# A change to a kernel

A Trainium2 kernel in raw Bass. Each change is traced through the code before it is run; then its result is given, and at the end why.

## The inputs

From the reference program:

~~~python
kernel_name = 'mk_seq_preln_d2_jaxref_r4_e1b466'
~~~

The reference program's inputs, by name, type and shape:

~~~text
L0_attn_x: float32 [1, 2048, 512]
L0_attn_W_xproj: float32 [96, 512]
L0_attn_W_dt: float32 [512, 64]
L0_attn_b_dt: float32 [512]
L0_attn_A_log: float32 [512, 16]
L0_attn_D_param: float32 [512]
L0_ffn_SU_ug: float32 [512]
L0_ffn_SU_dp: float32 [2048]
L0_ffn_Wscale_ug: float32 [4096]
L0_ffn_Wscale_dp: float32 [512]
L0_ffn_W_up: float32 [2048, 512]
L0_ffn_W_gate: float32 [2048, 512]
L0_ffn_W_down: float32 [512, 2048]
L1_attn_W_in: float32 [2048, 512]
L1_attn_conv_w: float32 [1024, 1024]
L1_attn_W_x: float32 [160, 1024]
L1_attn_W_dt: float32 [1024, 128]
L1_attn_b_dt: float32 [1024]
L1_attn_D: float32 [1024]
L1_attn_W_out: float32 [512, 1024]
L1_ffn_gate_w: float32 [64, 512]
L1_ffn_wg: float32 [64, 512, 192]
L1_ffn_wu: float32 [64, 512, 192]
L1_ffn_wd: float32 [64, 192, 512]
~~~

## The kernel

This version passes the check below. Parts that the changes do not touch are left out, as marked.

~~~python
import numpy as np
T, D = 2048, 512
P = 128
CH = 512
NCH = T // CH
TT = CH // P
KT = D // P
NS = 16
R = 64
F0 = 2048
M0 = F0 // P
HALF = M0 // 2
I1 = 1024
M1 = I1 // P
E, TOPK, CAP, FE = 64, 8, 128, 192
# ... lines 16 to 23 left out
HALVES = [(kind, c, part) for c in range(NCH) for kind, part in (("ffn", 0), ("ffn", 1), ("mixer", 0))]
# ... lines 25 to 32 left out
def build(nc, a):
# ... lines 34 to 40 left out
    sem = lambda n: top.enter_context(nc.semaphore(n))
    def wait(eng, s, v):
        if not (isinstance(v, int) and v <= 0):
            eng.wait_ge(s, v)
    def sb(ctx, name, shape, dt=fp32):
        return ctx.enter_context(nc.sbuf_tensor(name, shape, dt))
# ... lines 47 to 49 left out
    class Norm:
        def __init__(self, n, ctx):
# ... lines 52 to 57 left out
            self.xT = sem(n + "_xT")
            self.lo = sem(n + "_lo")
            self.st6 = sb(ctx, n + "_st6", [P, TT, 6])
# ... lines 61 to 66 stand in the diff
        ident = sb(small, "ident", [P, P])
        neghalf = sb(small, "neghalf", [P, TT])
        eps = sb(small, "eps", [P, TT])
        bank = [top.enter_context(nc.psum_tensor(f"bank{i}", [P, 512], fp32)) for i in range(8)]
        def norm_rstd(pool, n, c):
            pool.wait_ge(S_const, 1)
            pool.wait_ge(n.mv, c + 1)
# ... lines 74 to 82 stand in the diff
            xall = sb(A, "xall", [P, NCH, TT, D])
            wxp = sb(A, "wxp", [P, KT, P])
            wdt = sb(A, "wdt", [R, D])
# ... lines 86 to 93 left out
            cs = sb(A, "cs", [P, M2])
            state = sb(A, "state", [P, KT, NS])
            xnt = sb(A, "xnt", [P, 2, D])
# ... lines 97 to 102 stand in the diff
                raw_u = sb(prep_only, "raw_u", [P, 2, 4, 512])
                raw_d = sb(prep_only, "raw_d", [P, 2, M0 * P])
                wsdp = sb(prep_only, "wsdp", [P, D])
# ... lines 106 to 108 left out
            xn2T = sb(A, "xn2T", [P, 2, KT, CH], f32r)
# ... lines 110 to 116 left out
            xT = sb(A, "xT", [P, 2, KT, CH], f32r)
            y = [sb(A, f"y{i}", [P, KT, CH]) for i in range(2)]
            dl = [sb(A, f"dl{i}", [P, KT, CH]) for i in range(2)]
            u = sb(A, "u", [P, KT, CH])
            bx = sb(A, "bx", [P, KT, CH])
            hc = sb(A, "hc", [P, KT, CH])
            with ExitStack() as softplus_only:
                spr = sb(softplus_only, "spr", [P, KT, CH])
                spc = sb(softplus_only, "spc", [P, 2, CH])
            gate = sb(A, "gate", [P, KT, E])
            before_f = sb(A, "before_f", [P, P])
            before = sb(A, "before", [P, P], bf16)
            ones = sb(A, "ones", [P, P], bf16)
            chosen_sum = sb(A, "chosen_sum", [P, E], bf16)
            first_slot = sb(A, "first_slot", [P, E])
# ... lines 132 to 139 left out
            PB, PC, dA, PF = bank[0], bank[1], bank[2:4], bank[4:8]
            HB = bank[0:4]
# ... lines 142 to 144 left out
            S_bf = sem("butterfly"); S_sel = sem("selectors")
            S_su = [sem(f"up_stored{i}") for i in range(4)]; S_sd = [sem(f"down_stored{i}") for i in range(2)]
            S_wx = sem("winx_in"); S_cv = sem("conv_in"); S_pr = [sem("plain_in0"), sem("plain_in1")]
            S_fm = sem("fold_mm"); S_mh = sem("mixer_hi"); S_fl = sem("fold_lo"); S_wl = sem("plain_lo")
            S_ms = [sem("mixer_stored0"), sem("mixer_stored1")]
            S_ring = [sem(f"ring_in{i}") for i in range(RING)]; S_dk = sem("down_block_used")
# ... lines 151 to 157 stand in the diff
            S_g = sem("gate_mm"); S_up = sem("up_mm"); S_th = sem("tanh_done"); S_hg = sem("half_gated")
            S_gt = sem("gated"); S_ah = sem("gated_hi"); S_al = sem("gated_lo")
            S_dm = sem("down_mm"); S_de = sem("down_added"); S_x3 = sem("x3_stored")
# ... lines 161 to 164 left out
            HEAD = 5
            SPAN = 4 * NS
            state_at = lambda c, n, m: HEAD + SPAN * c + 4 * n + m
            DRAIN = HEAD + SPAN * NCH
# ... lines 169 to 182 left out
                spread(quanta[first:first + 2 * PER], range(state_at(c, 5, 0), state_at(c, 14, 1)))
# ... lines 184 to 211 stand in the diff
            LAST = route_at[-1] + 10
            def returned(what, c, i):
                if what == "yT":
                    return S_x1, TT * c + i + 1
                if what == "ffn_T":
                    return n2.lo, TT * c + i + 1
                if what == "mixer_T":
                    return n3.lo, TT * c + i + 1
                if what == "scan_T":
                    return n1.xT, TT * c + i + 1
                if what == "xdbl":
                    return S_h2, c + 1
                return S_rel, KT * c + i + 1
# ... lines 225 to 233 left out
            def tile_of(h, j):
                kind, _, part = HALVES[h]
# ... lines 236 to 239 left out
            def before_half(h):
                kind, c, part = HALVES[h]
# ... lines 242 to 244 left out
            with nc.Block() as block:
                @block.sync
                def _(sp):
# ... lines 248 to 254 left out
                    def load_raw(kind, g):
                        if kind == "d":
                            src = a["wdT"].rearrange("(m p) h -> p m h", p=P)[:, :, P * g:P * g + P]
                            sp.dma_start(rawd.rearrange("p (m h) -> p m h", m=M0), src).then_inc(S_rawd, 16)
                        else:
                            src = a["wgT" if g < 4 else "wuT"].rearrange("(k p) i -> p k i", p=P)[:, :, 512 * (g % 4):512 * (g % 4) + 512]
                            sp.dma_start(raw_u[:, g % 2], src).then_inc(S_raw[g % 2], 16)
                    def store_prep(i, m):
                        g = group_of[i]
                        sp.wait_ge(S_pl, 4 * i + m + 1)
                        if kinds[i] == "u":
                            for part in range(2):
                                dst = gate_up[g // 4, 4 * (g % 4):4 * (g % 4) + 4, :, m, part, :].rearrange("t p c -> p t c")
# ... lines 268 to 359 left out
                    for pos in range(LAST):
# ... lines 361 to 374 left out
                                fill_slots(4 * n, 4)
                        if pos == state_at(3, 0, 0):
                            for c in range(NCH):
                                zero_rows(c)
                        if pos == state_at(3, 8, 0):
                            sp.wait_ge(S_u, NCH)
                            for dst, src in ((gate[:, :, :], a["gateT"].rearrange("(k p) e -> p k e", p=P)), (before_f[:, :], a["before"]),
                                             (first_slot[:, :], a["first_slot"]), (number[:, :], a["number"])):
                                sp.dma_start(dst, src).then_inc(S_sm, 16)
                    sp.wait_ge(S_x3, 16 * NCH)
                    sp.wait_ge(S_fill, 16 * (2 + E // 4 + NCH))
                @block.tensor
                def _(pe):
                    def transposes(n, i, t, b, src):
                        pe.wait_ge(n.xn, i + 1)
                        for k in range(KT):
                            last = nc.tensor.transpose(b[:, k * P:(k + 1) * P], src[:, k * P:(k + 1) * P], ident[:, :])
                        last.then_inc(n.tp, 1)
# ... lines 393 to 396 left out
                    def quantum(h, kind, j):
                        kind_of_half, c, part = HALVES[h]
# ... lines 399 to 460 left out
                    def side(pos):
                        if pos in prep_at:
                            prep(*prep_at[pos])
                        if pos in fold_at:
                            fold(*fold_at[pos])
# ... lines 466 to 479 stand in the diff
                    def y_transposes(c, t, b):
                        pe.wait_ge(S_ya, NS * (c + 1))
                        for k in range(KT):
                            last = nc.tensor.transpose(b[:, k * P:(k + 1) * P], y[c % 2][:, k, t * P:(t + 1) * P], ident[:, :])
                        last.then_inc(S_yT, 1)
                    def xdbl(c, b):
                        pe.wait_ge(n1.xT, TT * c + TT)
                        for k in range(KT):
                            last = nc.tensor.matmul(b[:, :], wxp[:, k, :], y[c % 2][:, k, :], start=(k == 0), stop=(k == KT - 1))
                        last.then_inc(S_xd, 1)
# ... lines 490 to 515 stand in the diff
                        side(1)
                        xdbl(0, HB[0])
                        side(2)
                        for k in range(KT):
                            dt(0, k, HB[(k + 1) % 4])
                        side(3)
                        side(4)
                        pe.wait_ge(S_rel, TT)
# ... lines 524 to 546 stand in the diff
                        else:
                            pe.wait_ge(n4.xT, i)
                        transposes(n4, i, i % TT, HB[0], row[:, i % 2, 0:D])
# ... lines 550 to 590 left out
                def _(act):
# ... lines 592 to 616 left out
                    def side(pos):
# ... lines 618 to 631 left out
                    def evac(n, i, t, b, dst):
                        act.wait_ge(n.tp, i + 1)
                        nc.scalar.activation(dst[:, :, t * P:(t + 1) * P], b[:, :].rearrange("p (k q) -> p k q", k=KT),
                                             ACT.Copy).then_inc(n.xT, 1)
                    def split_x(c, b):
                        act.wait_ge(S_xd, c + 1)
                        nc.scalar.activation(dtr, b[0:R, :], ACT.Copy)
                        nc.scalar.activation(xdr[c % 2][:, :], b[:, :], ACT.Copy).then_inc(S_hi, 1)
                    def softplus_exp(c, k, b):
                        act.wait_ge(S_dt, KT * c + k + 1)
                        nc.scalar.activation(dl[c % 2][:, k, :], b[:, :], ACT.Abs, bias=b_dt[:, k:k + 1]).then_inc(S_abs, 1)
# ... lines 643 to 648 stand in the diff
                        nc.scalar.activation(dl[c % 2][:, :, :], dl[c % 2][:, :, :], ACT.Ln, bias=1.0).then_inc(S_ln, 1)
                    def y_init(c):
                        act.wait_ge(S_u, c + 1)
                        for k in range(KT):
                            last = nc.scalar.activation(y[c % 2][:, k, :], y[c % 2][:, k, :], ACT.Copy, scale=dpar[:, k:k + 1])
                        last.then_inc(S_yi, 1)
                    def decay(c, n, k):
                        i = KT * (NS * c + n) + k
# ... lines 657 to 679 stand in the diff
                        for k in range(KT):
                            softplus_exp(0, k, HB[(k + 1) % 4])
# ... lines 682 to 684 left out
                        y_init(0)
                        decay(0, 0, 0)
                        decay(0, 0, 1)
# ... lines 688 to 702 stand in the diff
                                decay(c, n + 1, 0)
                                decay(c, n + 1, 1)
                            elif c + 1 < NCH:
                                decay(c + 1, 0, 0)
# ... lines 707 to 712 stand in the diff
                    def route_T(i):
                        act.wait_ge(n4.tp, i + 1)
                        wait(act, S_lg, i)
                        nc.scalar.activation(x4T[:, :, :], HB[0][:, :].rearrange("p (k q) -> p k q", k=KT), ACT.Copy).then_inc(n4.xT, 1)
                    act.wait_ge(S_w, 16 * 10)
                    nc.scalar.activation(an[:, :, :], an[:, :, :], ACT.Exp).then_inc(S_an, 1)
# ... lines 719 to 729 stand in the diff
                        for c, t in mixer_T_in_drain:
                            if mixer_T_in_drain[c, t] == pos:
                                evac(n3, TT * c + t, t, HB[t], operand(half_of["mixer", c, 0])[:, 0])
# ... lines 733 to 739 left out
                def _(dve):
                    def stats(n, t, src):
                        nc.vector.bn_stats(n.st6[:, t, :], src[:, t, :]).then_inc(n.bn, 1)
                    def aggregate(n, c):
                        dve.wait_ge(S_const, 1)
                        dve.wait_ge(n.bn, TT * (c + 1))
# ... lines 746 to 756 stand in the diff
                        nc.vector.tensor_tensor(dst[:, 1, :, tok], b[:, :].rearrange("p (k q) -> p k q", k=KT),
                                                dst[:, 0, :, tok].bitcast(fp32), ALU.subtract).then_inc(n.lo, 1)
# ... lines 759 to 795 left out
                    def side(pos):
                        if pos - 1 in prep_at:
                            prep_lo(*prep_at[pos - 1])
                        if pos - 1 in fold_at:
                            fold_lo(*fold_at[pos - 1])
                        for h, kind, j in quanta_at.get(pos - 1, ()):
                            if kind == "up":
                                gated(h, j)
                            elif (kind, j) == ("down", HALF - 1):
                                down_added(h)
# ... lines 806 to 815 stand in the diff
                        nc.vector.tensor_tensor(u[:, :, :], dl[c % 2][:, :, :], y[c % 2][:, :, :], ALU.mult).then_inc(S_u, 1)
                    def x1_added(c, t, b):
                        dve.wait_ge(S_yT, TT * c + t + 1)
# ... lines 819 to 836 stand in the diff
                            stats(n3, t, xall[:, m])
                        aggregate(n3, m)
                    def scan_stats(c):
                        dve.wait_ge(S_x[c], 16)
                        for t in range(TT):
# ... lines 842 to 879 stand in the diff
                    def states(c):
                        for n in range(NS):
                            i = NS * c + n
                            dve.wait_ge(S_bb, i + 1)
                            wait(dve, S_sv, i)
                            wait(dve, S_cm, i)
# ... lines 886 to 892 stand in the diff
                            def scan(k):
                                dve.wait_ge(S_dA, KT * i + k + 1)
                                wait(dve, S_sv, NS * (c - 1) + n + 1)
                                nc.vector.tensor_tensor_scan(bx[:, k, :], dA[k % 2][:, :], bx[:, k, :], state[:, k, n:n + 1],
# ... lines 897 to 903 stand in the diff
                            scan(3)
                            side(state_at(c, n, 2))
                            norms(c, n, 2)
# ... lines 907 to 916 left out
                    def route(i, part):
# ... lines 918 to 920 left out
                        def after(s):
                            dve.wait_ge(S_const, 1)
                            dve.wait_ge(S_r, RS * i + s)
# ... lines 924 to 930 stand in the diff
                            nc.vector.reduce_max(rc[:, 0:1], HB[2][:, 0:E], AX.X).then_inc(S_r, 1)
                            after(1)
                            nc.vector.tensor_scalar(rc[:, 1:2], rc[:, 0:1], -1.0, None, ALU.mult).then_inc(S_r, 1)
# ... lines 934 to 950 left out
                        else:
# ... lines 952 to 964 left out
                            nc.vector.tensor_scalar(top8[:, 2, :], top8[:, 1, :], 0.0, FAR, ALU.is_equal, ALU.mult).then_inc(S_r, 1)
                            after(16)
                            nc.vector.scalar_tensor_tensor(out=idx[:, i % 2, :], in0=top8[:, 1, :], scalar=-1.0, in1=top8[:, 2, :],
# ... lines 968 to 973 stand in the diff
                    dve.wait_ge(S_an, 1)
                    nc.vector.tensor_scalar(an[:, :, :], an[:, :, :], -1.0, None, ALU.mult).then_inc(S_an, 1)
                    nc.vector.tensor_scalar(gsh[:, 0:M0], wsg, 0.5 / D ** 0.5, None, ALU.mult).then_inc(S_cs, 1)
# ... lines 977 to 980 left out
                    nc.vector.tensor_scalar(cs[:, 0:M0], cs[:, 0:M0], 0.5 / (D * F0 ** 0.5), None, ALU.mult).then_inc(S_cs, 1)
                    nc.vector.tensor_scalar(cs[:, M0:M2], cs[:, M0:M2], 0.5, None, ALU.mult).then_inc(S_cs, 1)
                    dve.wait_ge(S_st0, 1)
                    first_head()
                    for c in range(NCH):
                        states(c)
                    dve.wait_ge(S_sm, 16 * 4)
                    nc.vector.memset(ones[:, :], 1.0)
                    nc.vector.memset(chosen_sum[:, :], 0.0)
                    nc.vector.tensor_copy(before[:, :], before_f[:, :]).then_inc(S_bt, 1)
                    for pos in range(DRAIN, LAST):
                        side(pos)
# ... lines 993 to 1001 stand in the diff
                        if pos == DRAIN + 4:
# ... lines 1003 to 1012 stand in the diff
# ... lines 1013 to 1027 left out
                def _(pool):
                    def add(c, n):
# ... lines 1030 to 1041 left out
                    def side(pos):
                        for h, kind, j in quanta_at.get(pos - 2, ()):
                            if kind == "up":
                                gated_lo(h, j)
                    def butterfly(g, part):
# ... lines 1047 to 1067 left out
                    def correction(c, k):
                        pool.wait_ge(S_rs, KT * c + k + 1)
                        pool.wait_ge(S_rel, KT * c + k + 1)
                        nc.gpsimd.tensor_tensor(spc[:, k % 2, :], dl[c % 2][:, k, :], spc[:, k % 2, :], ALU.subtract).then_inc(S_co, 1)
                        pool.wait_ge(S_co, KT * c + k + 1)
                        nc.gpsimd.tensor_tensor(spr[:, k, :], spr[:, k, :], spc[:, k % 2, :], ALU.add).then_inc(S_sp, 1)
                    def softplus_sum(c):
                        pool.wait_ge(S_ln, c + 1)
                        pool.wait_ge(S_sp, KT * (c + 1))
                        nc.gpsimd.tensor_tensor(dl[c % 2][:, :, :], dl[c % 2][:, :, :], spr[:, :, :], ALU.add).then_inc(S_dl, 1)
                    def states(c):
                        for n in range(NS):
                            for m in range(4):
# ... lines 1081 to 1083 left out
                                if c >= 1 and (n, m) == (2, 2):
                                    norm_rstd(pool, n2, c - 1)
# ... lines 1086 to 1101 stand in the diff
                        nc.gpsimd.indirect_dma_start(a["slots"][:, :], bass.IndirectOffsetOnAxis(idx[:, i % 2, k:k + 1], 0),
                                                     row[:, i % 2, :], None, bounds_check=E * P - 1, oob_is_err=False).then_inc(S_sct[i % 2], 16)
                    norm_rstd(pool, n1, 0)
# ... lines 1105 to 1113 stand in the diff
                        side(pos)
                        if pos == DRAIN + 5:
# ... lines 1116 to 1337 left out
~~~

## The check

Each version is built for the chip and then run in the instruction-level simulator with its race detector on. The run must end, and the outputs must be finite and agree with the reference within bounds. A version can fail by a data race, a semaphore race, a deadlock, NaN or inf, wrong values, a read of memory that it has not written, or a refusal by the build. The simulator fills memory that was never written with NaN and refuses most reads of bytes that still belong to an earlier tile.

## Change 1, to the kernel above

~~~diff
--- before.py
+++ after.py
@@ -61,6 +61,10 @@
             self.mvt = sb(ctx, n + "_mvt", [P, TT, 2])
             self.vet = sb(ctx, n + "_vet", [P, TT])
             self.rst = sb(ctx, n + "_rst", [P, TT])
+            self.ngt = sb(ctx, n + "_ngt", [P, TT])
+            self.nbt = sb(ctx, n + "_nbt", [P, TT])
+            self.ng = sem(n + "_ng")
+            self.nb = sem(n + "_nb")
     with top:
         S_const = sem("constants_ready")
         small = top.enter_context(ExitStack())
@@ -74,9 +78,9 @@
             nc.gpsimd.tensor_tensor(n.vet[:, :], n.mvt[:, :, 1], eps[:, :], ALU.add).then_inc(n.ve, 1)
             pool.wait_ge(n.ve, c + 1)
             nc.gpsimd.tensor_tensor(n.rst[:, :], n.vet[:, :], neghalf[:, :], ALU.pow).then_inc(n.rs, 1)
-        def normalize(n, t, dst, src):
-            return nc.vector.tensor_scalar(dst, src[:, t, :], n.mvt[:, t, 0:1], n.rst[:, t:t + 1],
-                                           ALU.subtract, ALU.mult).then_inc(n.xn, 1)
+            pool.wait_ge(n.rs, c + 1)
+            pool.wait_ge(n.ng, c + 1)
+            nc.gpsimd.tensor_tensor(n.nbt[:, :], n.ngt[:, :], n.rst[:, :], ALU.mult).then_inc(n.nb, 1)
         A = ExitStack()
         with A:
             n1, n2, n3, n4 = (Norm(n, A) for n in ("n1", "n2", "n3", "n4"))
@@ -97,6 +101,8 @@
             dtr = xnt[0:R, 0, :]
             xdr = [sb(A, f"xdr{i}", [P, CH], f32r) for i in range(2)]
             th = sb(A, "th", [P, 2, CH])
+            one = sb(A, "one", [P, 1])
+            minus_one = sb(A, "minus_one", [P, 1])
             with ExitStack() as prep_only:
                 staged_u = sb(prep_only, "staged_u", [P, 2, 4, 512], f32r)
                 staged_d = sb(prep_only, "staged_d", [P, 2, 2, 512], f32r)
@@ -151,7 +157,7 @@
             S_an = sem("decay_rates"); S_cs = sem("scales_ready"); S_st0 = sem("state_zeroed")
             S_xd = sem("xdbl_mm"); S_hi = sem("xdbl_hi"); S_h2 = sem("xdbl_split"); S_dt = sem("dt_mm")
             S_abs = sem("sp_abs"); S_exp = sem("sp_exp"); S_ln = sem("sp_ln"); S_rel = sem("sp_relu")
-            S_sp = sem("sp_corrected"); S_rs = sem("sp_rounded"); S_co = sem("sp_rest"); S_dl = sem("delta_ready"); S_u = sem("u_ready"); S_yi = sem("y_init")
+            S_sp = sem("sp_corrected"); S_ro = sem("sp_one_added"); S_rs = sem("sp_rounded"); S_co = sem("sp_rest"); S_dl = sem("delta_ready"); S_u = sem("u_ready"); S_yi = sem("y_init")
             S_bb = sem("b_bcast"); S_cb = sem("c_bcast"); S_dA = sem("dA_ready"); S_bm = sem("bx_made")
             S_sc = sem("scanned"); S_sv = sem("state_saved"); S_cm = sem("h_weighted"); S_ya = sem("y_added")
             S_yT = sem("y_transposed"); S_x1 = sem("x1_made")
@@ -184,28 +190,29 @@
             spread(quanta[-4 * PER:-PER], range(DRAIN + 2, DRAIN + 2 + 3 * PER))
             spread(quanta[-PER:], range(DRAIN + 6 + 3 * PER, DRAIN + 6 + 4 * PER))
             END = DRAIN + 6 + 4 * PER
-            kinds = ["u", "u", "d"] * 4
+            kinds = [w for w in "duuuduuuduud"]
             group_of = [kinds[:i].count(kinds[i]) for i in range(len(kinds))]
             prep_places = list(range(1, HEAD)) + [state_at(0, n, m) for n in range(11) for m in range(4)]
             prep_at = {place: (i // 4, i % 4) for i, place in enumerate(prep_places)}
             fold_at = {state_at(0, 12 + m, 1): (0, m) for m in range(KT)} | {state_at(1, 1 + m, 1): (1, m) for m in range(KT)}
             FOLDS, PLAINS = 2 * KT, 2 * M1
             plain_at = {state_at(1, 5, 1) + 3 * i // 2: i for i in range(PLAINS)}
-            borrow_at = {}
+            borrowed_b, borrowed_c = {}, {}
             for c in range(NCH):
                 for t in range(TT):
+                    bank_of = borrowed_b if t % 2 else borrowed_c
                     if c >= 1:
-                        borrow_at[state_at(c, 1 + t // 2, t % 2)] = ("yT", c - 1, t)
-                        borrow_at[state_at(c, 3 + t // 2, t % 2)] = ("ffn_T", c - 1, t)
+                        bank_of[c, 1 + t // 2] = ("yT", c - 1, t)
+                        bank_of[c, 3 + t // 2] = ("ffn_T", c - 1, t)
                         if t < 2:
-                            borrow_at[state_at(c, 15, t)] = ("mixer_T", c - 1, t)
+                            bank_of[c, 15] = ("mixer_T", c - 1, t)
                     if c >= 2 and t >= 2:
-                        borrow_at[state_at(c, 0, t - 2)] = ("mixer_T", c - 2, t)
+                        bank_of[c, 0] = ("mixer_T", c - 2, t)
                     if c + 1 < NCH:
-                        borrow_at[state_at(c, 5 + t // 2, t % 2)] = ("scan_T", c + 1, t)
-                        borrow_at[state_at(c, 9 + t, 0)] = ("dt", c + 1, t)
+                        bank_of[c, 5 + t // 2] = ("scan_T", c + 1, t)
+                        bank_of[c, 9 + t // 2] = ("dt", c + 1, t)
                 if c + 1 < NCH:
-                    borrow_at[state_at(c, 7, 0)] = ("xdbl", c + 1, 0)
+                    borrowed_c[c, 7] = ("xdbl", c + 1, 0)
             mixer_T_in_drain = {(2, 2): DRAIN, (2, 3): DRAIN + 1, (3, 0): DRAIN + 4 + 3 * PER, (3, 1): DRAIN + 4 + 3 * PER,
                                 (3, 2): DRAIN + 5 + 3 * PER, (3, 3): DRAIN + 5 + 3 * PER}
             route_at = [DRAIN + 12 + 5 * i for i in range(12)] + [END + 1 + 3 * i for i in range(4)]
@@ -466,14 +473,16 @@
                         for q in quanta_at.get(pos, ()):
                             quantum(*q)
                     def bcast_b(c, n):
+                        if n and (c, n - 1) in borrowed_b:
+                            pe.wait_ge(*returned(*borrowed_b[c, n - 1]))
+                        if n == 0 and (c - 1, NS - 1) in borrowed_b:
+                            pe.wait_ge(*returned(*borrowed_b[c - 1, NS - 1]))
                         wait(pe, S_bm, NS * c + n)
                         nc.tensor.matmul(PB[:, :], sel[:, n:n + 1].to_broadcast([P, P]), xdr[c % 2][:, :],
                                          start=True, stop=True).then_inc(S_bb, 1)
                     def bcast_c(c, n):
-                        for m in (1, 0):
-                            if state_at(c, n, m) in borrow_at:
-                                pe.wait_ge(*returned(*borrow_at[state_at(c, n, m)]))
-                                break
+                        if (c, n) in borrowed_c:
+                            pe.wait_ge(*returned(*borrowed_c[c, n]))
                         wait(pe, S_cm, NS * c + n)
                         nc.tensor.matmul(PC[:, :], sel[:, NS + n:NS + n + 1].to_broadcast([P, P]), xdr[c % 2][:, :],
                                          start=True, stop=True).then_inc(S_cb, 1)
@@ -490,26 +499,27 @@
                     def dt(c, k, b):
                         pe.wait_ge(S_h2, c + 1)
                         nc.tensor.matmul(b[:, :], wdt[:, k * P:(k + 1) * P], dtr, start=True, stop=True).then_inc(S_dt, 1)
-                    def borrowed(c, n, m):
-                        if state_at(c, n, m) not in borrow_at:
-                            return
-                        what, b, i = borrow_at[state_at(c, n, m)]
-                        if m and state_at(c, n, 0) in borrow_at:
-                            pe.wait_ge(*returned(*borrow_at[state_at(c, n, 0)]))
-                        else:
-                            wait(pe, S_cm, NS * c + n)
-                        if what == "yT":
-                            y_transposes(b, i, PC)
-                        elif what == "ffn_T":
-                            transposes(n2, TT * b + i, i, PC, xnt[:, i % 2, :])
-                        elif what == "mixer_T":
-                            transposes(n3, TT * b + i, i, PC, xnt[:, i % 2, :])
-                        elif what == "scan_T":
-                            transposes(n1, TT * b + i, i, PC, xnt[:, i % 2, :])
-                        elif what == "xdbl":
-                            xdbl(b, PC)
-                        else:
-                            dt(b, i, PC)
+                    def borrowed(c, n):
+                        for b, lent in ((PC, borrowed_c), (PB, borrowed_b)):
+                            if (c, n) not in lent:
+                                continue
+                            what, of, i = lent[c, n]
+                            if b is PC:
+                                wait(pe, S_cm, NS * c + n)
+                            else:
+                                pe.wait_ge(S_bm, NS * c + n + 1)
+                            if what == "yT":
+                                y_transposes(of, i, b)
+                            elif what == "ffn_T":
+                                transposes(n2, TT * of + i, i, b, xnt[:, i % 2, :])
+                            elif what == "mixer_T":
+                                transposes(n3, TT * of + i, i, b, spr[:, i, :])
+                            elif what == "scan_T":
+                                transposes(n1, TT * of + i, i, b, xnt[:, i % 2, :])
+                            elif what == "xdbl":
+                                xdbl(of, b)
+                            else:
+                                dt(of, i, b)
                     def first_head():
                         for t in range(TT):
                             transposes(n1, t, t, HB[t], xnt[:, t % 2, :])
@@ -524,23 +534,25 @@
                         bcast_b(0, 0)
                     def states(c):
                         for n in range(NS):
-                            borrowed(c, n, 0)
                             side(state_at(c, n, 0))
-                            borrowed(c, n, 1)
+                            borrowed(c, n)
+                            if (c, n) not in borrowed_c:
+                                bcast_c(c, n)
                             side(state_at(c, n, 1))
-                            bcast_c(c, n)
+                            side(state_at(c, n, 2))
+                            if (c, n) in borrowed_c:
+                                bcast_c(c, n)
                             if n + 1 < NS:
                                 bcast_b(c, n + 1)
                             elif c + 1 < NCH:
                                 bcast_b(c + 1, 0)
-                            side(state_at(c, n, 2))
                             side(state_at(c, n, 3))
                     def mixer_T(c, t):
                         if c == 2:
                             pe.wait_ge(S_cm, NS * NCH)
                         else:
                             pe.wait_ge(S_r, RS * 3 * TT)
-                        transposes(n3, TT * c + t, t, HB[t], xnt[:, t % 2, :])
+                        transposes(n3, TT * c + t, t, HB[t], spr[:, t, :])
                     def route_T(i):
                         if i == 0:
                             pe.wait_ge(n2.lo, TT * NCH)
@@ -643,6 +655,12 @@
                         nc.scalar.activation(spr[:, k, :], b[:, :], ACT.Relu, bias=b_dt[:, k:k + 1]).then_inc(S_rel, 1)
                         act.wait_ge(S_abs, KT * c + k + 1)
                         nc.scalar.activation(dl[c % 2][:, k, :], dl[c % 2][:, k, :], ACT.Exp, scale=-1.0).then_inc(S_exp, 1)
+                    def rounded_sum(c, k):
+                        act.wait_ge(S_exp, KT * c + k + 1)
+                        wait(act, S_sp, KT * c + k - 1)
+                        nc.scalar.activation(spc[:, k % 2, :], dl[c % 2][:, k, :], ACT.Identity, bias=one[:, 0:1]).then_inc(S_ro, 1)
+                        act.wait_ge(S_ro, KT * c + k + 1)
+                        nc.scalar.activation(spc[:, k % 2, :], spc[:, k % 2, :], ACT.Identity, bias=minus_one[:, 0:1]).then_inc(S_rs, 1)
                     def softplus_ln(c):
                         act.wait_ge(S_exp, KT * (c + 1))
                         act.wait_ge(S_sp, KT * (c + 1))
@@ -657,23 +675,46 @@
                         act.wait_ge(S_dl, c + 1)
                         wait(act, S_sc, i - 1)
                         nc.scalar.activation(dA[k % 2][:, :], dl[c % 2][:, k, :], ACT.Exp, scale=an[:, k, n:n + 1]).then_inc(S_dA, 1)
-                    def borrowed(pos):
-                        if pos not in borrow_at:
-                            return
-                        what, c, i = borrow_at[pos]
-                        if what == "ffn_T":
-                            evac(n2, TT * c + i, i, PC, xn2T[:, 0])
-                        elif what == "mixer_T":
-                            evac(n3, TT * c + i, i, PC, xT[:, 0])
-                        elif what == "scan_T":
-                            evac(n1, TT * c + i, i, PC, y[c % 2])
-                        elif what == "xdbl":
-                            split_x(c, PC)
-                        elif what == "dt":
-                            softplus_exp(c, i, PC)
+                    def borrowed(c, n):
+                        for b, lent in ((PC, borrowed_c), (PB, borrowed_b)):
+                            if (c, n) not in lent:
+                                continue
+                            what, of, i = lent[c, n]
+                            if what == "ffn_T":
+                                evac(n2, TT * of + i, i, b, xn2T[:, 0])
+                            elif what == "mixer_T":
+                                evac(n3, TT * of + i, i, b, xT[:, 0])
+                            elif what == "scan_T":
+                                evac(n1, TT * of + i, i, b, y[of % 2])
+                            elif what == "xdbl":
+                                split_x(of, b)
+                            elif what == "dt":
+                                softplus_exp(of, i, b)
+                    def normed(n, c, t, dst):
+                        act.wait_ge(n.nb, c + 1)
+                        nc.scalar.activation(dst, xall[:, c, t, :], ACT.Identity, bias=n.nbt[:, t:t + 1],
+                                             scale=n.rst[:, t:t + 1]).then_inc(n.xn, 1)
+                    def norms(c, n, m):
+                        if c >= 1:
+                            if (n, m) in ((2, 3), (3, 2)):
+                                for t in ((0, 1) if n == 2 else (2, 3)):
+                                    wait(act, n2.tp, TT * (c - 1) + t - 1 if n == 3 else 0)
+                                    normed(n2, c - 1, t, xnt[:, t % 2, :])
+                            if (n, m) == (14, 3):
+                                for t in range(TT):
+                                    normed(n3, c - 1, t, spr[:, t, :])
+                        if c + 1 < NCH and (n, m) in ((4, 3), (5, 2)):
+                            for t in ((0, 1) if n == 4 else (2, 3)):
+                                wait(act, n2.tp, TT * c)
+                                wait(act, n1.tp, TT * (c + 1) + t - 1 if n == 5 else 0)
+                                normed(n1, c + 1, t, xnt[:, t % 2, :])
                     def first_head():
                         for t in range(TT):
-                            evac(n1, t, t, HB[t], y[0])
+                            wait(act, n1.tp, t - 1)
+                            normed(n1, 0, t, xnt[:, t % 2, :])
+                            if t >= 1:
+                                evac(n1, t - 1, t - 1, HB[t - 1], y[0])
+                        evac(n1, TT - 1, TT - 1, HB[TT - 1], y[0])
                         side(1)
                         split_x(0, HB[0])
                         side(2)
@@ -688,15 +729,20 @@
                     def states(c):
                         for n in range(NS):
                             i = NS * c + n
-                            borrowed(state_at(c, n, 0))
                             side(state_at(c, n, 0))
                             decay(c, n, 2)
                             decay(c, n, 3)
-                            borrowed(state_at(c, n, 1))
+                            norms(c, n, 0)
+                            borrowed(c, n)
                             side(state_at(c, n, 1))
-                            if n == 13 and c + 1 < NCH:
+                            norms(c, n, 1)
+                            if n in (9, 10) and c + 1 < NCH:
+                                rounded_sum(c + 1, 2 * n - 18)
+                                rounded_sum(c + 1, 2 * n - 17)
+                            if n == 12 and c + 1 < NCH:
                                 softplus_ln(c + 1)
                             side(state_at(c, n, 2))
+                            norms(c, n, 2)
                             act.wait_ge(S_sc, KT * (i + 1))
                             nc.scalar.activation(state[:, :, n:n + 1], bx[:, :, CH - 1:CH], ACT.Copy).then_inc(S_sv, 1)
                             if n + 1 < NS:
@@ -707,6 +753,7 @@
                                 decay(c + 1, 0, 1)
                                 y_init(c + 1)
                             side(state_at(c, n, 3))
+                            norms(c, n, 3)
                     def route_exp(i):
                         act.wait_ge(S_r, RS * i + 2)
                         nc.scalar.activation(rt[:, 0, :], HB[2][:, 0:E], ACT.Exp, bias=rc[:, 1:2], accum_out=rc[:, 2:3]).then_inc(S_ex, 1)
@@ -719,11 +766,19 @@
                     nc.scalar.activation(sel[:, :], self32[:, :], ACT.Copy).then_inc(S_sel, 1)
                     act.wait_ge(S_an, 2)
                     act.wait_ge(S_cs, 5)
+                    act.wait_ge(S_const, 1)
                     first_head()
                     for c in range(NCH):
                         states(c)
                     for pos in range(DRAIN, LAST):
                         side(pos)
+                        if pos in (DRAIN + 6, DRAIN + 8):
+                            for t in range(pos - DRAIN - 6, pos - DRAIN - 4):
+                                wait(act, n2.tp, TT * (NCH - 1) + t - 1 if t >= 2 else 0)
+                                normed(n2, NCH - 1, t, xnt[:, t % 2, :])
+                        if pos == mixer_T_in_drain[3, 0] - 1:
+                            for t in range(TT):
+                                normed(n3, NCH - 1, t, spr[:, t, :])
                         if pos in (DRAIN + 7, DRAIN + 9):
                             for t in range(pos - DRAIN - 7, pos - DRAIN - 5):
                                 evac(n2, TT * (NCH - 1) + t, t, HB[t], xn2T[:, 0])
@@ -746,11 +801,8 @@
                         for t in range(TT):
                             last = nc.vector.bn_aggr(n.mvt[:, t, :], n.st6[:, t, :])
                         last.then_inc(n.mv, 1)
-                    def normed(n, c, t, src):
-                        dve.wait_ge(n.rs, c + 1)
-                        if t >= 2:
-                            dve.wait_ge(n.tp, TT * c + t - 1)
-                        normalize(n, t, xnt[:, t % 2, :], src)
+                        dve.wait_ge(n.mv, c + 1)
+                        nc.vector.tensor_scalar(n.ngt[:, :], n.mvt[:, :, 0], -1.0, None, ALU.mult).then_inc(n.ng, 1)
                     def split_lo(n, i, t, b, dst):
                         dve.wait_ge(n.xT, i + 1)
                         tok = slice(t * P, (t + 1) * P)
@@ -806,10 +858,19 @@
                     def split_x_lo(c, b):
                         dve.wait_ge(S_hi, c + 1)
                         nc.vector.tensor_tensor(xdr[c % 2][96:P, :], b[96:P, :], xdr[c % 2][96:P, :].bitcast(fp32), ALU.subtract).then_inc(S_h2, 1)
-                    def rounded_sum(c, k):
-                        dve.wait_ge(S_exp, KT * c + k + 1)
-                        wait(dve, S_sp, KT * c + k - 1)
-                        nc.vector.tensor_scalar(spc[:, k % 2, :], dl[c % 2][:, k, :], 1.0, 1.0, ALU.add, ALU.subtract).then_inc(S_rs, 1)
+                    def first_softplus():
+                        for k in range(KT):
+                            dve.wait_ge(S_exp, k + 1)
+                            dve.wait_ge(S_rel, k + 1)
+                            wait(dve, S_sp, k - 1)
+                            nc.vector.tensor_scalar(spc[:, k % 2, :], dl[0][:, k, :], 1.0, 1.0, ALU.add, ALU.subtract).then_inc(S_rs, 1)
+                            dve.wait_ge(S_rs, k + 1)
+                            nc.vector.tensor_tensor(spc[:, k % 2, :], dl[0][:, k, :], spc[:, k % 2, :], ALU.subtract).then_inc(S_co, 1)
+                            dve.wait_ge(S_co, k + 1)
+                            nc.vector.tensor_tensor(spr[:, k, :], spr[:, k, :], spc[:, k % 2, :], ALU.add).then_inc(S_sp, 1)
+                        dve.wait_ge(S_ln, 1)
+                        dve.wait_ge(S_sp, KT)
+                        nc.vector.tensor_tensor(dl[0][:, :, :], dl[0][:, :, :], spr[:, :, :], ALU.add).then_inc(S_dl, 1)
                     def delta_x(c):
                         dve.wait_ge(S_dl, c + 1)
                         dve.wait_ge(n1.xT, TT * (c + 1))
@@ -819,18 +880,19 @@
                         nc.vector.tensor_tensor(xall[:, c, t, :], xall[:, c, t, :], b[:, :], ALU.add).then_inc(S_x1, 1)
                         dve.wait_ge(S_x1, TT * c + t + 1)
                         stats(n2, t, xall[:, c])
-                    def borrowed(pos):
-                        if pos not in borrow_at:
-                            return
-                        what, c, i = borrow_at[pos]
-                        if what == "yT":
-                            x1_added(c, i, PC)
-                        elif what == "ffn_T":
-                            split_lo(n2, TT * c + i, i, PC, xn2T)
-                        elif what == "mixer_T":
-                            split_lo(n3, TT * c + i, i, PC, xT)
-                        elif what == "xdbl":
-                            split_x_lo(c, PC)
+                    def borrowed(c, n):
+                        for b, lent in ((PC, borrowed_c), (PB, borrowed_b)):
+                            if (c, n) not in lent:
+                                continue
+                            what, of, i = lent[c, n]
+                            if what == "yT":
+                                x1_added(of, i, b)
+                            elif what == "ffn_T":
+                                split_lo(n2, TT * of + i, i, b, xn2T)
+                            elif what == "mixer_T":
+                                split_lo(n3, TT * of + i, i, b, xT)
+                            elif what == "xdbl":
+                                split_x_lo(of, b)
                     def mixer_stats(m):
                         dve.wait_ge(S_de, TT * (half_of["ffn", m, 1] + 1))
                         for t in range(TT):
@@ -842,38 +904,18 @@
                             stats(n1, t, xall[:, c])
                         aggregate(n1, c)
                     def norms(c, n, m):
-                        if c >= 1:
-                            if (n, m) == (2, 1):
-                                aggregate(n2, c - 1)
-                            if (n, m) in ((2, 3), (3, 2)):
-                                for t in ((0, 1) if n == 2 else (2, 3)):
-                                    wait(dve, n3.tp, TT * (c - 1))
-                                    normed(n2, c - 1, t, xall[:, c - 1])
-                            if (n, m) == (14, 1):
-                                mixer_stats(c - 1)
-                            if n + 1 == NS and m >= 2 or (n, m) == (14, 3):
-                                for t in ((0, 1) if n == 14 else (m,)):
-                                    dve.wait_ge(S_dt, KT * min(c + 2, NCH))
-                                    dve.wait_ge(n2.tp, TT * c)
-                                    normed(n3, c - 1, t, xall[:, c - 1])
-                        if c + 1 < NCH:
-                            if (n, m) == (3, 3):
-                                scan_stats(c + 1)
-                            if (n, m) in ((4, 3), (5, 2)):
-                                for t in ((0, 1) if n == 4 else (2, 3)):
-                                    wait(dve, n2.tp, TT * c)
-                                    normed(n1, c + 1, t, xall[:, c + 1])
-                            if 9 <= n < 9 + KT and m == 2:
-                                rounded_sum(c + 1, n - 9)
+                        if c >= 1 and (n, m) == (2, 1):
+                            aggregate(n2, c - 1)
+                        if c >= 1 and (n, m) == (14, 1):
+                            mixer_stats(c - 1)
+                        if c + 1 < NCH and (n, m) == (3, 3):
+                            scan_stats(c + 1)
                     def first_head():
                         scan_stats(0)
-                        for t in range(TT):
-                            normed(n1, 0, t, xall[:, 0])
                         side(1)
                         split_x_lo(0, HB[0])
                         side(2)
-                        for k in range(KT):
-                            rounded_sum(0, k)
+                        first_softplus()
                         side(3)
                         side(4)
                         delta_x(0)
@@ -886,7 +928,6 @@
                             dve.wait_ge(S_u, c + 1)
                             nc.vector.tensor_tensor(bx[:, :, :], u[:, :, :], PB[:, :].unsqueeze(1).to_broadcast([P, KT, CH]),
                                                     ALU.mult).then_inc(S_bm, 1)
-                            borrowed(state_at(c, n, 0))
                             side(state_at(c, n, 0))
                             norms(c, n, 0)
                             dve.wait_ge(S_bm, i + 1)
@@ -897,7 +938,7 @@
                                                              ALU.mult, ALU.add).then_inc(S_sc, 1)
                             scan(0)
                             scan(1)
-                            borrowed(state_at(c, n, 1))
+                            borrowed(c, n)
                             side(state_at(c, n, 1))
                             norms(c, n, 1)
                             scan(2)
@@ -924,7 +965,8 @@
                         if part == 0:
                             wait(dve, S_sct[i % 2], 16 * TOPK * (i // 2))
                             dve.wait_ge(n4.rs, i + 1)
-                            normalize(n4, t, r[:, 0:D], xall[:, c])
+                            nc.vector.tensor_scalar(r[:, 0:D], xall[:, c, t, :], n4.mvt[:, t, 0:1], n4.rst[:, t:t + 1],
+                                                    ALU.subtract, ALU.mult).then_inc(n4.xn, 1)
                         elif part == 1:
                             nc.vector.tensor_copy(r[:, ROW - 1:ROW], number[:, :])
                             dve.wait_ge(S_lg, i + 1)
@@ -968,6 +1010,8 @@
                                                            op0=ALU.add, op1=ALU.add).then_inc(S_r, 1)
                     nc.vector.memset(state[:, :, :], 0.0).then_inc(S_st0, 1)
                     nc.vector.memset(eps[:, :], EPS)
+                    nc.vector.memset(one[:, :], 1.0)
+                    nc.vector.memset(minus_one[:, :], -1.0)
                     nc.vector.memset(gsh[:, M0:M2], 0.5)
                     nc.vector.memset(neghalf[:, :], -0.5).then_inc(S_const, 1)
                     dve.wait_ge(S_w, 16 * 10)
@@ -993,9 +1037,6 @@
                         for c, t in mixer_T_in_drain:
                             if c == 3 and mixer_T_in_drain[c, t] == pos + 2 and t == 0:
                                 mixer_stats(c)
-                            if c == 3 and mixer_T_in_drain[c, t] == pos + 1:
-                                dve.wait_ge(n2.tp, TT * NCH)
-                                normed(n3, c, t, xall[:, c])
                             if mixer_T_in_drain[c, t] == pos:
                                 split_lo(n3, TT * c + t, t, HB[t], operand(half_of["mixer", c, 0]))
                         c = NCH - 1
@@ -1003,10 +1044,6 @@
                             for t in range(TT):
                                 x1_added(c, t, HB[t])
                             aggregate(n2, c)
-                        if pos in (DRAIN + 6, DRAIN + 8):
-                            for t in range(pos - DRAIN - 6, pos - DRAIN - 4):
-                                dve.wait_ge(n3.tp, TT * c)
-                                normed(n2, c, t, xall[:, c])
                         if pos in (DRAIN + 7, DRAIN + 9):
                             for t in range(pos - DRAIN - 7, pos - DRAIN - 5):
                                 split_lo(n2, TT * c + t, t, HB[t], xn2T)
@@ -1086,16 +1123,19 @@
                                 if c >= 1 and (n, m) == (14, 2):
                                     norm_rstd(pool, n3, c - 1)
                                 if c + 1 < NCH:
-                                    if (n, m) == (4, 2):
+                                    if (n, m) == (4, 1):
                                         norm_rstd(pool, n1, c + 1)
-                                    if 9 <= n < 9 + KT and m == 3:
-                                        correction(c + 1, n - 9)
-                                    if (n, m) == (13, 3):
+                                    if n in (9, 10) and m == 3:
+                                        correction(c + 1, 2 * n - 18)
+                                        correction(c + 1, 2 * n - 17)
+                                    if (n, m) == (13, 1):
                                         softplus_sum(c + 1)
+                                if c == 0 and (n, m) in butterflies:
+                                    for part in butterflies[n, m]:
+                                        butterfly(1 + n // 4, part)
                             add(c, n)
-                            if c == 0:
-                                for part in {2: (0,), 0: (1, 2), 1: ()}[n % 3] if 2 <= n < 10 else ():
-                                    butterfly((n + 1) // 3, part)
+                    butterflies = {(0, 1): (0,), (1, 1): (1,), (2, 1): (2,), (4, 1): (0,), (5, 1): (1,), (6, 1): (2,),
+                                   (8, 1): (0, 1), (9, 1): (2,)}
                     def rows_out(i, k):
                         if k == 0:
                             pool.wait_ge(S_r, RS * (i + 1))
@@ -1105,9 +1145,6 @@
                     pool.wait_ge(S_w, 16 * 10)
                     for part in range(3):
                         butterfly(0, part)
-                    for k in range(KT):
-                        correction(0, k)
-                    softplus_sum(0)
                     for c in range(NCH):
                         states(c)
                     for pos in range(DRAIN, LAST):
~~~

### Trace

1. Hunks in order.
- Norm: new `ngt`, `nbt` ([P,4]) and semaphores `ng`, `nb`.
- `norm_rstd`: a third Pool op writes `nbt`; `normalize` goes.
- New [P,1] tensors `one` and `minus_one`; semaphore `S_ro`.
- Prep order `kinds` permuted.
- `borrow_at` is split into `borrowed_b` (bank PB) and `borrowed_c` (bank PC).
- PE: `bcast_b`, `bcast_c`, `borrowed`, `states`; the mixer transposes now read `spr[:, t, :]` instead of `xnt`.
- ACT: `rounded_sum`, `borrowed`, `normed` and `norms`; n3 goes into `spr`.
- DVE: `aggregate` writes `ngt`; `first_softplus`; the n1, n2 and n3 norms leave this engine.
- Constants memset; drain norms move to ACT.
- Pool: norm positions, corrections and butterflies move.

2. Norm constants. DVE writes `ngt` after `dve.wait_ge(n.mv, c + 1)` and increments `ng`. Pool waits for `n.rs` and `n.ng`, then multiplies and increments `nb`. ACT waits `n.nb, c + 1`, then computes rst*x + (-mean*rst), the same formula as before. All operands are SBUF, legal for Pool and ACT. Does the next chunk overwrite `rst` too early? ACT's reads for n1 of chunk c+1 sit at n=4,5; the next `aggregate(n1)` on DVE comes at n=3 of the following chunk, after DVE has waited on later `S_dA` increments of the same FIFO ACT queue. That order closes it. How n4 is aggregated is left out.

3. Constants for the rounding. `one` and `minus_one` are memset by DVE ahead of the `neghalf` memset that increments `S_const`, and ACT has `act.wait_ge(S_const, 1)` before `first_head`. Closed for all later uses.

4. Softplus. Chunk 0: `first_softplus` waits `S_exp` and `S_rel`, rounds, subtracts, adds, each behind its own semaphore; ACT's ln waits `S_sp` 4; the sum increments `S_dl`. For c+1, dt 0 and 1 come at n=9 and dt 2 and 3 at n=10. At n=9 ACT rounds k=0,1; Pool corrects k=0,1 at (9,3); at n=10, k=2 waits `S_sp` for k=0. ln at n=12, sum at (13,1). No cycle appears.

5. Lent banks. At (1,1): `borrowed_c` is yT 0 and `borrowed_b` is yT 1. PE waits `S_cm` 17 for PC and `S_bm` 18 for PB, transposes, and DVE adds after `scan(1)`. `bcast_c(1,1)` waits `returned`, and `bcast_b(1,2)` waits `S_x1` 2. Can DVE block PE here? Scans 2 and 3 need `decay(c,n,2)` and `decay(c,n,3)`, which ACT issues before `borrowed`. At n=15, PC holds mixer_T 0 and PB mixer_T 1; `bcast_b(c+1, 0)` finds `borrowed_b[c, 15]` through its second test, the one for n == 0. Last chunk: no following broadcast. Closed.

6. Norm timing. n2 tiles 0,1 are normalized at (2,3), after `aggregate(n2)` at (2,1) and Pool at (2,2); they are transposed at n=3. Tiles 2,3 at (3,2) wait `n2.tp` t-1, so the `xnt` slot is free. n1: Pool at (4,1), ACT at (4,3) and (5,2), PE at n=5 and n=6. Ordered.

7. Prep and butterflies. Kinds are d u u u d u u u d u u d: eight u, four d. The d places are i=0 (positions 1..4), i=4 at (0,3), i=8 at (0,7), i=11 at (0,10). Butterfly 0 precedes the states; 1 ends at (2,1), 2 at (6,1), 3 at (9,1). Each precedes its user. The staging waits are left out.

8. Who owns the bytes of `spr` when the mixer norm uses it? `spr` and `spc` are entered on `softplus_only`, whose `with` ends before `gate = sb(A, "gate", [P, KT, E])`. So `spr` (4*512*4 = 8192 bytes per partition) and `spc` (4096) are freed and the following tensors take their place: `gate` 1024 bytes, `before_f` 512, `before` 256, `ones` 256, `chosen_sum` 128, `first_slot` 256, then those in left-out lines. That reuse is what SP's `sp.wait_ge(S_u, NCH)` guards: the DMAs into `gate`, `before_f`, `first_slot`, `number` start only when the last delta has been consumed. In the old code nothing wrote `spr` after that.

9. Now the new writes. For c=1 and 2, `(n, m) == (14, 3)` writes `spr` after Pool's `softplus_sum` at (13,1): ACT waits `n3.nb`, incremented later on the Pool queue by (14,2), and each Pool core takes its share in order. No overlay data is loaded yet, so these trips close.

10. For c=3 they do not. At `state_at(3, 8, 0)` SP issues the four DMAs with `S_sm` increments. At (3,14,3) ACT runs `normed(n3, 2, t, spr[:, t, :])` for t=0..3, with waits `n3.nb` only. `spr[:, 0]` covers bytes 0..2047, exactly `gate`, `before_f`, `before`, `ones`, `chosen_sum` and part of `first_slot`. Does any wait order the DMA before ACT? The printed reader of `S_sm` is DVE, `dve.wait_ge(S_sm, 16 * 4)`, which comes after `states(3)`. Pool's `nb` comes from DVE's `ng` and `mv` at (3,14,1), before that wait. ACT's printed path therefore has no edge from the DMA completion; issue by SP is not completion, per the Trainium skill's DMA page. On the printed lines nothing orders the DMA write and the ACT write that meet in the same SBUF bytes.

11. Ordered or not, the data would also be lost: `gate` and `before_f` hold normalized tokens when the router uses them, and the drain repeats it with `normed(n3, NCH - 1, t, spr[:, t, :])` just before `mixer_T_in_drain[3, 0]`, over `ones` and `chosen_sum`, which DVE fills after the states. The routing logits would be wrong even on a lucky schedule.

12. Weighing. Norm constants, lent banks, softplus and butterflies hold on the printed lines. The overlay of `spr` by `gate` and its neighbours is the fault. The pair in chunk 3, unordered on the printed lines, is met first, before the router reads the ruined weights; wrong values, or a refused read, are the alternatives if the pair were ordered by a left-out wait. The forecast is a data race between the `gate` load and ACT's write to `spr`.

Verdict before the run: it fails with a data race (chance of passing: 5 in 100).

### Result

The version deadlocked.

~~~text
DeadlockException: Deadlock detected!
simulate(): machine quiescent with 6 timeline(s) still parked — deadlock:
  Core 0: ACT waits for an instruction of its own.
  The program has branches, so an instruction said to be still to come may never run.
  Core 0: ACT is stuck at I-6713 (Activation, kernel.py:663): sp_one_added (Sem190) is 1 and must be >= 5. ACT I-6716 (Activation, kernel.py:661) would add 1, but comes 2 instructions after this wait, on the same engine; 10 more instructions would add to it.
  Core 0: PE is stuck at I-1326 (EventSemaphore, just before kernel.py:501): h_weighted (Sem202) is 9 and must be >= 10. DVE I-8816 (TensorTensor, kernel.py:954) would add 1, but comes 3 instructions after I-8811, where DVE is stuck; 54 more instructions would add to it.
  Core 0: DVE is stuck at I-8811 (EventSemaphore, just before kernel.py:835): prep_hi (Sem151) is 41 and must be >= 42. ACT I-6721 (Activation, kernel.py:619) would add 1, but comes 5 instructions after I-6713, where ACT is stuck; 6 more instructions would add to it.
  Core 0: SP is stuck at I-213 (DMACopy, kernel.py:275): prep_lo (Sem152) is 41 and must be >= 42. DVE I-8812 (TensorScalarPtr, kernel.py:835) would add 1, but comes 1 instruction after I-8811, where DVE is stuck; 6 more instructions would add to it.
  Core 0: PL is stuck at I-11879 (EventSemaphore, just before kernel.py:1108): sp_rounded (Sem191) is 4 and must be >= 5. ACT I-6713 (Activation, kernel.py:663) would add 1, but ACT is stuck at it; 11 more instructions would add to it.
~~~

## Trying a fix

ACT's line says `sp_one_added` is 1 and must be >= 5. Only `rounded_sum` increments `S_ro`, and it runs on ACT from chunk 1 on; chunk 0 is rounded by `first_softplus` on DVE, which increments `S_rs` four times but never `S_ro`. The first call, c=1 and k=0, makes `S_ro` 1 and waits for KT * 1 + 0 + 1 = 5. Pool then lacks `sp_rounded` 5, and DVE lacks ACT's `prep_hi` 42. The change's new count set it off. The wait must start from zero: KT * (c - 1) + k + 1. Other softplus counts include chunk 0. Behind it stands the overlay of steps 9 to 11: chunk 3's mixer tiles need `xnt`, and the gate loads must follow the last `spr` transposes, `n3.tp` 8.

~~~diff
--- before.py
+++ after.py
@@ -386,4 +386,5 @@
                         if pos == state_at(3, 8, 0):
                             sp.wait_ge(S_u, NCH)
+                            sp.wait_ge(n3.tp, TT * (NCH - 2))
                             for dst, src in ((gate[:, :, :], a["gateT"].rearrange("(k p) e -> p k e", p=P)), (before_f[:, :], a["before"]),
                                              (first_slot[:, :], a["first_slot"]), (number[:, :], a["number"])):
@@ -514,5 +515,5 @@
                                 transposes(n2, TT * of + i, i, b, xnt[:, i % 2, :])
                             elif what == "mixer_T":
-                                transposes(n3, TT * of + i, i, b, spr[:, i, :])
+                                transposes(n3, TT * of + i, i, b, spr[:, i, :] if of + 2 < NCH else xnt[:, i % 2, :])
                             elif what == "scan_T":
                                 transposes(n1, TT * of + i, i, b, xnt[:, i % 2, :])
@@ -553,5 +554,5 @@
                         else:
                             pe.wait_ge(S_r, RS * 3 * TT)
-                        transposes(n3, TT * c + t, t, HB[t], spr[:, t, :])
+                        transposes(n3, TT * c + t, t, HB[t], xnt[:, t % 2, :])
                     def route_T(i):
                         if i == 0:
@@ -660,5 +661,5 @@
                         wait(act, S_sp, KT * c + k - 1)
                         nc.scalar.activation(spc[:, k % 2, :], dl[c % 2][:, k, :], ACT.Identity, bias=one[:, 0:1]).then_inc(S_ro, 1)
-                        act.wait_ge(S_ro, KT * c + k + 1)
+                        act.wait_ge(S_ro, KT * (c - 1) + k + 1)
                         nc.scalar.activation(spc[:, k % 2, :], spc[:, k % 2, :], ACT.Identity, bias=minus_one[:, 0:1]).then_inc(S_rs, 1)
                     def softplus_ln(c):
@@ -702,6 +703,10 @@
                                     normed(n2, c - 1, t, xnt[:, t % 2, :])
                             if (n, m) == (14, 3):
-                                for t in range(TT):
-                                    normed(n3, c - 1, t, spr[:, t, :])
+                                for t in range(TT if c + 1 < NCH else 2):
+                                    normed(n3, c - 1, t, spr[:, t, :] if c + 1 < NCH else xnt[:, t, :])
+                            if c + 1 == NCH and (n, m) == (15, 2):
+                                for t in (2, 3):
+                                    act.wait_ge(n3.tp, TT * (c - 1) + t - 1)
+                                    normed(n3, c - 1, t, xnt[:, t % 2, :])
                         if c + 1 < NCH and (n, m) in ((4, 3), (5, 2)):
                             for t in ((0, 1) if n == 4 else (2, 3)):
@@ -777,7 +782,9 @@
                                 wait(act, n2.tp, TT * (NCH - 1) + t - 1 if t >= 2 else 0)
                                 normed(n2, NCH - 1, t, xnt[:, t % 2, :])
-                        if pos == mixer_T_in_drain[3, 0] - 1:
-                            for t in range(TT):
-                                normed(n3, NCH - 1, t, spr[:, t, :])
+                        for t in range(TT):
+                            if pos == mixer_T_in_drain[3, t] - 1:
+                                act.wait_ge(n2.tp, TT * NCH)
+                                wait(act, n3.tp, TT * (NCH - 1) + t - 1 if t >= 2 else 0)
+                                normed(n3, NCH - 1, t, xnt[:, t % 2, :])
                         if pos in (DRAIN + 7, DRAIN + 9):
                             for t in range(pos - DRAIN - 7, pos - DRAIN - 5):
~~~

The first `S_ro` wait asks for 1, which its own preceding increment supplies, and every later one follows the same count, so ACT, Pool and DVE move on past n=9. Chunk 3's mixer tiles stay out of the gate's bytes, and `xnt` is reused only behind `n3.tp` and `n2.tp`. No space is added. The remaining risks are left-out lines: how n4 meets the new `n.ng` wait, and other tenants of the old `spr` bytes. Passing is more likely than not. Chance of passing: 66 in 100.

The patched version passed the check.

The pass confirms the `S_ro` count and ends the deadlock; the patched version was not run on a chip. The patch cures the fault. It gives up the four-slot `spr` for the mixer tiles of chunks 2 and 3, which share the two slots of `xnt` again; chunks 0 and 1 keep it. "Chunk 3's mixer tiles" is too narrow: trip c=3 normalizes chunk 2's. No run tested the overlay hunks alone, so the need for them is not proven.

## Why change 1 failed

The rule is that a wait for at least a count, met by later instructions of its own engine alone, never ends: the engine stands at the wait and cannot reach them. It comes from the code and the message. Before the change the lines were safe because `rounded_sum` was one DVE instruction with no wait on itself, and it ran for chunk 0 too, so `KT * c` was true for `S_rs`. A chip would hang too: the Trainium skill's PSUM page calls the ScalarE queue strict FIFO, so the later increments cannot overtake the wait (not run).

The trace in hindsight. Step 4 failed. It checked `S_sp` for k=2 and ended "No cycle appears", but never counted `S_ro`, which step 1 had named as new. The same step said that `first_softplus` does chunk 0; listing the increments of `S_ro` beside its wait would have shown the gap.

Step 10 also overstates its bytes. By step 8's sizes, `gate`, `before_f`, `before` and `ones` fill exactly 2048, so `spr[:, 0]` does not reach `chosen_sum` or `first_slot`; the later tiles of `spr` do.

Step 9 closed trip c=2 too early. PE reads tiles 2 and 3 of that trip from `spr` only at (3,0), and the printed wait before the gate loads, `S_u` at `NCH`, does not order the loads after those reads. Left-out lines of SP may order them; the patch does so with `n3.tp` 8.

The overlay of `spr` named in steps 8 to 11 looks real on the printed lines, but no run showed it: its first conflicting write is in chunk 3, ACT stopped at the first rounding for chunk 1, and the patched version had already moved those writes to `xnt`. Step 12's forecast of a data race was wrong for this run, and its statement that softplus holds on the printed lines repeats the error of step 4.

To carry over. When the first trip of a loop is handled by a separate routine on another engine, recount every semaphore of the remaining routine: a wait target with `KT * c` holds only if chunk 0 makes its increments too.
